# A change to a kernel

A Trainium2 kernel in raw Bass. Each change is traced through the code before it is run; then its result is given, and at the end why.

## The inputs

The reference program's inputs, by name, type and shape:

~~~text
L0_attn_x: float32 [1, 2048, 128]
L0_attn_Wq: float32 [128, 128]
L0_attn_bq: float32 [128]
L0_attn_Wk: float32 [128, 128]
L0_attn_bk: float32 [128]
L0_attn_Wv: float32 [128, 128]
L0_attn_bv: float32 [128]
L0_attn_q_conv: float32 [128, 4]
L0_attn_k_conv: float32 [128, 4]
L0_attn_v_conv: float32 [128, 4]
L0_attn_Wa: float32 [128, 16]
L0_attn_ba: float32 [16]
L0_attn_Wb: float32 [128, 16]
L0_attn_bb: float32 [16]
L0_attn_Wg: float32 [128, 128]
L0_attn_bg: float32 [128]
L0_attn_gn_scale: float32 [128]
L0_attn_gn_bias: float32 [128]
L0_attn_Wo: float32 [128, 128]
L0_attn_bo: float32 [128]
L0_ffn_Wr1: float32 [128, 64]
L0_ffn_br1: float32 [64]
L0_ffn_ln_scale: float32 [64]
L0_ffn_ln_bias: float32 [64]
L0_ffn_Wr2: float32 [64, 8]
L0_ffn_br2: float32 [8]
L0_ffn_W1: float32 [8, 128, 1024]
L0_ffn_b1: float32 [8, 1024]
L0_ffn_W2: float32 [8, 512, 128]
L0_ffn_b2: float32 [8, 128]
L1_attn_ln1_scale: float32 [128]
L1_attn_ln1_bias: float32 [128]
L1_attn_Wq: float32 [128, 16, 8]
L1_attn_bq: float32 [16, 8]
L1_attn_Wk: float32 [128, 16, 8]
L1_attn_bk: float32 [16, 8]
L1_attn_Wv: float32 [128, 16, 8]
L1_attn_bv: float32 [16, 8]
L1_attn_Wo: float32 [16, 8, 128]
L1_attn_bo: float32 [128]
L1_attn_ln2_scale: float32 [128]
L1_attn_ln2_bias: float32 [128]
L1_attn_W1: float32 [128, 512]
L1_attn_b1: float32 [512]
L1_attn_W2: float32 [512, 128]
L1_attn_b2: float32 [128]
L1_ffn_Win: float32 [128, 64]
L1_ffn_bin_: float32 [64]
L1_ffn_W1: float32 [64, 16]
L1_ffn_b1: float32 [64, 16]
L1_ffn_W2: float32 [64, 16]
L1_ffn_b2: float32 [64]
L1_ffn_Wout: float32 [64, 128]
L1_ffn_bout: float32 [128]
L2_attn_wq: float32 [128, 128]
L2_attn_wk: float32 [128, 128]
L2_attn_wv: float32 [128, 128]
L2_attn_wgq: float32 [128, 64]
L2_attn_wgk: float32 [128, 64]
L2_attn_wgv: float32 [128, 64]
L2_attn_r_out_w: float32 [64, 128]
L2_attn_gate_local_w: float32 [16, 8]
L2_attn_gate_remote_w: float32 [16, 8]
L2_attn_w_out: float32 [128, 128]
L2_ffn_W_r: float32 [128, 128]
L2_ffn_W_k: float32 [128, 128]
L2_ffn_W_v: float32 [128, 128]
L2_ffn_mu_r: float32 [128]
L2_ffn_mu_k: float32 [128]
L3_attn_Wq: float32 [128, 1024]
L3_attn_Wkv: float32 [128, 2048]
L3_attn_Wo: float32 [1024, 128]
L3_attn_bo: float32 [128]
L3_ffn_attn_nw: float32 [128]
L3_ffn_attn_nb: float32 [128]
L3_ffn_wg: float32 [128, 8]
L3_ffn_inter_w: float32 [8, 128, 512]
L3_ffn_inter_b: float32 [8, 512]
L3_ffn_output_w: float32 [8, 512, 128]
L3_ffn_output_b: float32 [8, 128]
L3_ffn_res_inter_w: float32 [128, 512]
L3_ffn_res_inter_b: float32 [512]
L3_ffn_res_output_w: float32 [512, 128]
L3_ffn_res_output_b: float32 [128]
L3_ffn_res_coef: float32 [128, 2]
~~~

## The kernel

This version passes the check below. Parts that the changes do not touch are left out, as marked.

~~~python
import math
from contextlib import ExitStack, contextmanager
import concourse.bass as bass
from concourse import mybir
F32 = mybir.dt.float32
ALU = mybir.AluOpType
ACT = mybir.ActivationFunctionType
AX = mybir.AxisListType
ds = bass.ds
P = 128
TOK = 2048
CH = 512
NCH = TOK // CH
NT = TOK // P
HEADS, HD = 16, 8
# ... lines 16 to 23 left out
def cs(c):
    return slice(c * CH, (c + 1) * CH)
@contextmanager
def stage(nc, *signals):
    sems = [nc.alloc_semaphore(f"{name}_{nc.next_id()}") for name in signals]
    with nc.Block() as block:
        yield (block, *sems)
    nc.clear_and_free_semaphores(sems)
    nc.all_engine_barrier()
# ... lines 33 to 45 left out
    at, n = {}, 0
# ... lines 47 to 49 left out
        at[name] = n
        n += rows
    return at, -(-n // P)
def constants(nc, m, inp, alloc, x_dram):
    at, tiles = row_of_vectors()
    m.at = at
# ... lines 56 to 66 left out
    with ExitStack() as own:
        rows = own.enter_context(sbuf(nc, "vector_rows", [P, tiles, P]))
        turned = own.enter_context(psum(nc, "vectors_turned", [P, tiles, CH]))
        with stage(nc, "rows_zeroed", "ones_set", "shaped", "rows_loaded", "vectors_turned", "cols_ready",
# ... lines 71 to 102 left out
            def load(eng, names):
                for name in names:
                    tile, r = divmod(at[name], P)
                    src = inp[name]
                    if len(src.shape) == 2:
                        src = src.rearrange("a b -> (a b)")
# ... lines 109 to 140 left out
        ps = own.enter_context(psum(nc, "x_turned", [P, NCH, CH]))
# ... lines 142 to 155 left out
        ps = own.enter_context(psum(nc, "y_turned", [P, NCH, CH]))
# ... lines 157 to 177 left out
def layernorm(nc, m, src, dst, eps, width=P, scale=None, bias=None, after=None, loads=()):
# ... lines 179 to 247 left out
SEG = 32
NSEG = TOK // SEG
PAIRS = SEG // 2
# ... lines 251 to 254 left out
    sb = lambda name, shape: own.enter_context(sbuf(nc, name, shape))
# ... lines 256 to 272 left out
        sb = lambda name, shape: own.enter_context(sbuf(nc, name, shape))
# ... lines 274 to 442 left out
        sb = lambda name, shape: own.enter_context(sbuf(nc, name, shape))
# ... lines 444 to 447 left out
        ps = own.enter_context(psum(nc, "proj", [P, 2, 4, CH]))
# ... lines 449 to 589 left out
def l0_recur(nc, m, r, w1, w2):
    with ExitStack() as own:
        sb = lambda name, shape: own.enter_context(sbuf(nc, name, shape))
# ... lines 593 to 601 left out
        half = lambda x: x[:].rearrange("p t k j -> p (t k j)").rearrange("p (j f) -> p j f", f=P)
# ... lines 603 to 613 left out
        with stage(nc, "z_set", "qa_ready", "bd_ready", "us_ready", "os_ready", "zs_ready", "zks_ready", "az_ready",
# ... lines 615 to 692 left out
            def _(pe):
# ... lines 694 to 700 left out
                def part(n):
# ... lines 702 to 796 left out
            def _(act):
# ... lines 798 to 802 left out
                def part(n):
# ... lines 804 to 849 left out
                def state_blocks(g):
# ... lines 851 to 856 left out
                    for h in range(HEADS):
                        act.activation(Sb[:, g % 2, :, h * HD:(h + 1) * HD], T[:, js(g), :], ACT.Copy,
                                       scale=m.head_ones[:, h * HD:h * HD + 1]).then_inc(s_blocks, 1)
# ... lines 860 to 944 left out
        sb = lambda name, shape: own.enter_context(sbuf(nc, name, shape))
# ... lines 946 to 949 left out
        ps = own.enter_context(psum(nc, "group_sums", [P, CH]))
# ... lines 951 to 997 left out
        sb = lambda name, shape: own.enter_context(sbuf(nc, name, shape))
# ... lines 999 to 1016 left out
def layer0(nc, m, inp):
    with ExitStack() as own:
        sb = lambda name, shape: own.enter_context(sbuf(nc, name, shape))
# ... lines 1020 to 1027 left out
        r.expert_rows = nc.dram_tensor(f"slots_out_{nc.next_id()}", [TILES * TILE, P], F32, kind="Internal").ap()
# ... lines 1029 to 1040 left out
ST = CAP // P
SLOTS = EXPERTS * CAP
DROPPED = float(2 * SLOTS)
def layer3_moe(nc, m, inp, r):
    with ExitStack() as own:
        sb = lambda name, shape: own.enter_context(sbuf(nc, name, shape))
        w1, w2 = sb("w_up3", [P, EXPERTS, FF]), sb("w_down3", [P, EXPERTS, FT, P])
        b2 = sb("b_down3", [P, EXPERTS, P])
        disp = nc.dram_tensor(f"dispatched_{nc.next_id()}", [SLOTS, P], F32, kind="Internal").ap()
        r.expert_rows = nc.dram_tensor(f"expert_rows_{nc.next_id()}", [SLOTS, P], F32, kind="Internal").ap()
# ... lines 1051 to 1058 left out
        sb = lambda name, shape: own.enter_context(sbuf(nc, name, shape))
# ... lines 1060 to 1222 left out
def moe_experts(nc, m, r, disp, w1, w2, b2, loaded, scattered):
    with ExitStack() as own:
        sb = lambda name, shape: own.enter_context(sbuf(nc, name, shape))
# ... lines 1226 to 1232 left out
        with stage(nc, "rows0", "rows1", "rows2", "rows3", "turned", "features", "up", "hidden", "down", "biased") as (
# ... lines 1234 to 1236 left out
            def _(sp):
                sp.wait_ge(scattered, 16 * NT)
                src = disp.rearrange("(n p) f -> p n f", p=P)
                for c in range(NCH):
                    sp.dma_start(slots[:, 4 * c:4 * c + 4, :], src[:, 4 * c:4 * c + 4, :]).then_inc(rows[c], 16)
                dst = r.expert_rows.rearrange("(e s p) f -> p e s f", s=ST, p=P)
                for e in range(EXPERTS):
                    sp.wait_ge(biased, e + 1)
                    sp.dma_start(dst[:, e, :, :], out[:, e, :, :]).then_inc(r.stored, 16)
                sp.wait_ge(r.stored, 16 * EXPERTS)
            @block.tensor
            def _(pe):
# ... lines 1249 to 1255 left out
                def down_of(e):
                    if e >= 2:
                        pe.wait_ge(biased, e - 1)
# ... lines 1259 to 1297 left out
def bias_out(dve, e, down, biased, dps, b2, out):
    dve.wait_ge(down, e + 1)
    dve.tensor_tensor(out[:, e, :, :], dps[:, e % 2, 0:CAP].rearrange("p (s f) -> p s f", f=P),
                      b2[:, e, :].unsqueeze(1).to_broadcast([P, ST, P]), ALU.add).then_inc(biased, 1)
def hidden_mlp_and_units(nc, m, w, src, base):
    FIRST = 3
    with ExitStack() as own:
        sb = lambda name, shape: own.enter_context(sbuf(nc, name, shape))
# ... lines 1306 to 1309 left out
        with stage(nc, "cleared", "up", "hidden", "down", "based", "added", "units_in", "units_ready", "relued", "summed",
# ... lines 1311 to 1313 left out
            def _(pe):
# ... lines 1315 to 1320 left out
                for c in range(NCH):
                    for f in range(FT):
                        if c:
                            pe.wait_ge(hidden, (c - 1) * FT + f + 1)
                        pe.matmul(ups[:, f, :], w.up[:, f * P:(f + 1) * P], src[:, cs(c)], start=True, stop=True).then_inc(up, 1)
# ... lines 1326 to 1383 left out
def layer1_attention(nc, m, inp):
    KEPS = 1e-3
    with ExitStack() as own:
        sb = lambda name, shape: own.enter_context(sbuf(nc, name, shape))
        y, q, xres = sb("l1_y", [P, TOK]), sb("phi_q", [P, TOK]), sb("x_res", [P, TOK])
        wq, wkv, wo, bkv = sb("w_q", [P, P]), sb("w_kv", [P, 2 * P]), sb("w_o", [P, P]), sb("b_kv", [1, 2 * P])
# ... lines 1390 to 1400 left out
        with ExitStack() as inner:
# ... lines 1402 to 1404 left out
            with stage(nc, "kv_tokens", "q_logits", "kv_raw", "k_ready", "v_ready", "kv_sum", "ones_set", "blocks", "q_ready",
# ... lines 1406 to 1409 left out
                def _(pe):
# ... lines 1411 to 1427 left out
                    for c in range(NCH):
                        pe.matmul(qps[:, c, :], wq[:], y[:, cs(c)], start=True, stop=True).then_inc(q_logits, 1)
# ... lines 1430 to 1456 left out
        with ExitStack() as inner:
# ... lines 1458 to 1460 left out
            with stage(nc, "num_ready", "den_ready", "logged", "inverted", "attn_ready", "projected", "res_ready", "res_biased") as (
                    block, num_ready, den_ready, logged, inverted, attn_ready, projected, res_ready, res_biased):
                @block.tensor
                def _(pe):
                    def project(c):
                        pe.wait_ge(attn_ready, c + 1)
                        if c >= 2:
                            pe.wait_ge(res_ready, c - 1)
                        pe.matmul(ops[:, c % 2, :], wo[:], q[:, cs(c)], start=True, stop=True).then_inc(projected, 1)
# ... lines 1470 to 1478 left out
                def _(act):
                    act.preload_act_table_set(LN_EXP)
                    for c in range(NCH):
# ... lines 1482 to 1484 left out
                        act.activation(inv[:, c, :], inv[:, c, :], ACT.Exp, scale=-1.0).then_inc(inverted, 1)
                @block.vector
                def _(dve):
                    def residual(c):
                        dve.wait_ge(projected, c + 1)
                        dve.scalar_tensor_tensor(out=xres[:, cs(c)], in0=ops[:, c % 2, :], scalar=m.col("L1_attn_bo"),
                                                 in1=m.xn[:, cs(c)], op0=ALU.add, op1=ALU.add).then_inc(res_ready, 1)
# ... lines 1492 to 1501 left out
        w.inp, w.out = sb("w_in", [P, 2, 2, w.U]), sb("w_out", [P, 2, P])
        w.w1, w.b1, w.w2 = sb("unit_w1", [P, w.INNER]), sb("unit_b1", [P, w.INNER]), sb("unit_w2", [P, w.INNER])
        w.ends = sb("unit_biases", [P, 2])
        half = lambda h: slice(h * w.U, (h + 1) * w.U)
# ... lines 1506 to 1514 left out
def layer2_ffn(nc, m, inp):
    with ExitStack() as own:
        sb = lambda name, shape: own.enter_context(sbuf(nc, name, shape))
# ... lines 1518 to 1524 left out
        ps = own.enter_context(psum(nc, "rk", [P, 4, CH]))
        vps = own.enter_context(psum(nc, "v", [P, 2, CH]))
        mus = ("L2_ffn_mu_r", "L2_ffn_mu_k")
        with stage(nc, "w_turned", "w_ready", "om_ready", "zeroed", "prev_ready", "first", "mixed", "r_logits", "k_logits",
# ... lines 1529 to 1558 left out
            def _(pool):
                pool.memset(prev[:, 0:1], 0.0).then_inc(zeroed, 1)
                pool.tensor_copy(prev[:, 1:TOK], m.xn[:, 0:TOK - 1]).then_inc(prev_ready, 1)
# ... lines 1562 to 1583 left out
WIN = 32
LAT, LH = 64, 8
NEG = -1e30
def l2_window(nc, m, inp, r):
# ... lines 1588 to 1590 left out
    with ExitStack() as own:
        sb = lambda name, shape: own.enter_context(sbuf(nc, name, shape))
# ... lines 1593 to 1596 left out
        wv = sb("w_v", [P, P])
# ... lines 1598 to 1608 left out
        with stage(nc, "padded", "k_cut", "masks_set", "v_zeroed", "q_masked", "x_copied", "v_raw", "scored",
# ... lines 1610 to 1624 left out
            def at(t, s, off):
                return t[:, s * KW + off:s * KW + off + KW] if isinstance(s, int) else t[:, ds(s * KW + off, KW)]
            G8 = [P, 8, KW]
            @block.gpsimd
            def _(pool):
                pool.memset(vm[:], 0.0).then_inc(v_zeroed, 1)
                pool.memset(xpad[:, 0:WIN], 0.0).then_inc(padded, 1)
                pool.tensor_copy(xpad[:, WIN:], m.xn[:]).then_inc(padded, 1)
# ... lines 1633 to 1635 left out
                for q in range(4):
                    part = mask[q * WIN:(q + 1) * WIN, :]
# ... lines 1638 to 1640 left out
                for q in range(4):
                    part = mask[q * WIN:(q + 1) * WIN, :]
# ... lines 1643 to 1649 left out
                def prepare(s, par):
                    if not before(s, 2):
                        pool.wait_ge(scored, s - 1)
                        pool.wait_ge(v_raw, s - 1)
# ... lines 1654 to 1672 left out
            def _(pe):
                pe.wait_ge(k_cut, 4)
                pe.wait_ge(padded, 3)
                def front(s, par):
# ... lines 1677 to 1684 left out
                    mm.then_inc(v_raw, 1)
# ... lines 1686 to 1690 left out
                    mm.then_inc(scored, 1)
# ... lines 1692 to 1716 left out
            def _(act):
                def exp(s, k):
                    act.wait_ge(less_max, s + 1)
                    act.activation(x[:, k], x[:, k], ACT.Exp).then_inc(exped, 1)
                def values(s, k):
                    if not before(s, 4):
                        act.wait_ge(out_raw, s - 3)
                    act.wait_ge(v_raw, s + 1)
                    for i in range(2):
                        rows = slice(64 * i, 64 * i + 64)
                        act.activation(vm[rows, k, :].rearrange("p (q n w e) -> p q n w e", q=2, w=4, e=HD)[:, :, 0:8, i, :],
                                       vps[rows, k % 2, 0:2 * P].rearrange("p (n q w e) -> p q n w e", q=2, w=2, e=HD)[:, :, :, i, :],
                                       ACT.Copy).then_inc(v_masked, 1)
                def pick(s, par):
                    act.wait_ge(out_raw, s + 1)
                    for a in range(4):
                        rows = slice(WIN * a, WIN * a + WIN)
                        act.activation(at(r.local, s, 0)[rows].rearrange("p (b i) -> p b i", b=2),
                                       ops[rows, par, 0:2 * P].rearrange("p (b a i) -> p b a i", b=2, a=4)[:, :, a, :],
                                       ACT.Copy).then_inc(local_ready, 1)
# ... lines 1737 to 1740 left out
                def body(s, k):
# ... lines 1742 to 1747 left out
                    act.activation(pt[:, par].rearrange("p a n -> p (a n)"), tps[:, par, :], ACT.Copy).then_inc(pt_ready, 1)
# ... lines 1749 to 1755 left out
            def _(dve):
# ... lines 1757 to 1759 left out
                def front(s, k):
# ... lines 1761 to 1763 left out
                    dve.wait_ge(scored, s + 1)
# ... lines 1765 to 1777 left out
                def middle(s, k):
                    dve.wait_ge(exped, s + 1)
# ... lines 1780 to 1792 left out
def l2_latent(nc, m, inp, r):
# ... lines 1794 to 1796 left out
    with ExitStack() as own:
        sb = lambda name, shape: own.enter_context(sbuf(nc, name, shape))
# ... lines 1799 to 1815 left out
        with stage(nc, "mask_set", "pooled", "kv_raw", "blocks", "q_raw", "q_ready", "scored", "shifted", "maxed",
# ... lines 1817 to 1836 left out
            def _(pool):
                pool.memset(lmask[:], 0.0).then_inc(mask_set, 1)
                pool.wait_ge(mask_set, 1)
                for q in range(4):
                    part = lmask[q * 32:(q + 1) * 32]
# ... lines 1842 to 1849 left out
            def _(pe):
# ... lines 1851 to 1855 left out
                def project(n):
                    if not before(n, 1):
                        pe.wait_ge(q_ready, n)
                    pe.matmul(qps[:, 0:P], wg[:, 0:2, :].rearrange("p a n -> p (a n)"), tile(m.xn, n), start=True, stop=True).then_inc(q_raw, 1)
                def score(n, par):
# ... lines 1861 to 1863 left out
                    pe.matmul(sps[:, par, :], gq[:, par, :], gk[:].rearrange("p h n -> p (h n)"), start=True, stop=True)\
                      .then_inc(scored, 1)
# ... lines 1866 to 1889 left out
            def _(act):
                def copy_q(n, par):
                    act.wait_ge(q_raw, n + 1)
                    if not before(n, 2):
                        act.wait_ge(scored, n - 1)
                    act.activation(gq[:, par, :], qps[:, 0:P], ACT.Copy).then_inc(q_ready, 1)
                def exp(n, k):
                    act.wait_ge(less_max, n + 1)
                    act.activation(x[:, k], x[:, k], ACT.Exp).then_inc(exped, 1)
                def body(n, k):
# ... lines 1900 to 1907 left out
                    act.activation(pt[:, par].rearrange("p a n -> p (a n)"), tps[:, par, :], ACT.Copy).then_inc(pt_ready, 1)
# ... lines 1909 to 1914 left out
            def _(dve):
                CHUNK = TOK // NL
                dve.tensor_reduce(pm[:], m.xn[:].rearrange("p (n c) -> p n c", c=CHUNK), AX.X, ALU.add).then_inc(pooled, 1)
# ... lines 1918 to 1936 left out
                def front(n, k):
# ... lines 1938 to 1941 left out
                    dve.wait_ge(scored, n + 1)
# ... lines 1943 to 1947 left out
                def middle(n, k):
                    dve.wait_ge(exped, n + 1)
# ... lines 1950 to 1968 left out
def layer2_attention(nc, m, inp):
    with ExitStack() as own:
        sb = lambda name, shape: own.enter_context(sbuf(nc, name, shape))
# ... lines 1972 to 1978 left out
        with ExitStack() as inner:
            r.k = inner.enter_context(sbuf(nc, "l2_k", [P, TOK]))
            with psum(nc, "qk_proj", [P, 2, NCH, CH]) as ps, stage(nc, "q_raw", "k_raw", "q_ready", "k_ready", "gates") as (
                    block, q_raw, k_raw, q_ready, k_ready, gates):
                @block.tensor
                def _(pe):
                    for c in range(NCH):
                        pe.matmul(ps[:, 0, c, :], w[:, 0, :], m.xn[:, cs(c)], start=True, stop=True).then_inc(q_raw, 1)
                        pe.matmul(ps[:, 1, c, :], w[:, 1, :], m.xn[:, cs(c)], start=True, stop=True).then_inc(k_raw, 1)
                @block.scalar
                def _(act):
                    for c in range(NCH):
                        act.wait_ge(q_raw, c + 1)
                        act.activation(r.q[:, cs(c)], ps[:, 0, c, :], ACT.Copy).then_inc(q_ready, 1)
                @block.vector
                def _(dve):
                    for i, name in enumerate(("L2_attn_gate_local_w", "L2_attn_gate_remote_w")):
                        dve.tensor_scalar(gate_w[:, i, :], m.head_ones[:], m.col(name), None, ALU.mult).then_inc(gates, 1)
                    for c in range(NCH):
                        dve.wait_ge(k_raw, c + 1)
# ... lines 1999 to 2005 left out
        with stage(nc, "logits", "gated", "rem_raw", "local_scaled", "rem_scaled", "mixed", "projected", "added") as (
                block, logits, gated, rem_raw, local_scaled, rem_scaled, mixed, projected, added):
            @block.tensor
            def _(pe):
                def project(c):
                    pe.wait_ge(mixed, c + 1)
                    if c >= 2:
                        pe.wait_ge(added, c - 1)
                    pe.matmul(ops[:, c % 2, :], w[:, 2, :], r.local[:, cs(c)], start=True, stop=True).then_inc(projected, 1)
                for c in range(NCH):
# ... lines 2016 to 2021 left out
                    if c:
                        project(c - 1)
                project(NCH - 1)
# ... lines 2025 to 2049 left out
F16 = mybir.dt.float16
def weave(a, b, early=0.0):
    out, i = [], 0
    for j, y in enumerate(b):
# ... lines 2054 to 2058 left out
def layer3_attention(nc, m, inp, r):
    H, DH = 16, 64
    SCALE, EPS = DH ** -0.5, 1e-8
    LIFT = 2.0 ** 14
    VW = 2 * DH + 1
    PAIRS = NT // 2
# ... lines 2065 to 2074 stand in the diff
    for p in range(2, NT + 2):
        for half in (1, 0):
            slot_of[p, half] = len(slots)
            slots.append((p, half))
    assert len(slots) % RING == 0
    for p in range(2):
        for half in (1, 0):
            slot_of[p, half] = slot_of[NT + p, half] - len(slots)
    def banks(p, half):
        s = slot_of[p, half] % RING
        return slice(2 * s, 2 * s + 2)
    exps_of = lambda p: (1, 0) if ORDER[p] >= NT // 2 else (0,)
# ... lines 2087 to 2089 left out
    def place(p):
        t = ORDER[p]
        return p // 2 % 2, (0 if p % 2 == 0 else ORDER[p - 1] + 1), t + 1
    held_by = lambda p: (p - 4, p - 3) if p in (0, 2) else (p - 4,)
    def wait(eng, sem, value):
        if not isinstance(value, int) or value > 0:
            eng.wait_ge(sem, value)
    def heads(eng, prologue, head, epilogue):
        prologue(lambda per_head, k, ahead=0: per_head * (ahead - 1) + k)
        def pair(i, first, last):
            for par in range(2):
                head(lambda per_head, k, ahead=0: i * (2 * per_head) + (par + ahead) * per_head + k,
                     par, i, first and par == 0, last and par == 1)
        for i in range(H // 2):
            pair(i, i == 0, i == H // 2 - 1)
        epilogue(lambda per_head, k, ahead=0: H * per_head + ahead * per_head + k)
    def heads_in_line(prologue, head, epilogue):
        prologue(lambda per_head, k, ahead=0: per_head * (ahead - 1) + k)
        for h in range(H):
            head(lambda per_head, k, ahead=0: (h + ahead) * per_head + k, h % 2, h, h == 0, h == H - 1)
        epilogue(lambda per_head, k, ahead=0: H * per_head + ahead * per_head + k)
    def shift(at, par, p, n=NT):
        d = p // n
        return (lambda per_head, k, ahead=0: at(per_head, k, ahead + d)), (par if d == 0 else 1 - par), p % n
    with ExitStack() as own:
        sb = lambda name, shape, dt=F32: own.enter_context(nc.sbuf_tensor(f"{name}_{nc.next_id()}", shape, dt))
# ... lines 2116 to 2124 stand in the diff
            pTh, pTl = sb("pT_high", [P, 2, BLOCKS, P], F16), sb("pT_low", [P, 2, BLOCKS, P], F16)
            tri = sb("past", [P, P])
            mx, bias = sb("half_max", [P, 2, 2]), sb("exp_bias", [P, NT])
            raw = sb("o_raw", [P, 2, NT, VW])
            den = sb("den", [P, 2, 2, NT])
# ... lines 2130 to 2140 stand in the diff
                turns_by = lambda p: 16 * (p // 4 + 1)
                PER_SLOT = NT // 4
                def turned_before(eng, turned, at, p):
                    for before in held_by(p):
                        now, _, b = shift(at, 0, before)
                        wait(eng, turned[b % 4], now(16 * PER_SLOT, turns_by(b)))
# ... lines 2147 to 2155 stand in the diff
                        wait(sp, summed, at(PAIRS, p // 2 + 1 - 2))
                        sp.dma_start_transpose(pTh[:, buf, b0:b0 + n, :], flat(ph[:, buf, b0:b0 + n, :]))\
                          .then_inc(high_turned[p % 4], 16)
                    def turn_low(at, p):
                        buf, b0, n = place(p)
                        wait(sp, p_low, at(NT, p + 1))
                        sp.dma_start_transpose(pTl[:, buf, b0:b0 + n, :], flat(pl[:, buf, b0:b0 + n, :]))\
                          .then_inc(low_turned[p % 4], 16)
                    def prologue(at):
                        sp.dma_start(wv[:], inp["L3_attn_Wkv"][:, ds(H * DH, H * DH)]).then_inc(wv_loaded, 16)
                        load(0)
                        load(1)
                    def head(at, par, h, first, last):
                        for p in range(NT):
                            if not first or p >= 1:
# ... lines 2171 to 2177 stand in the diff
                    heads_in_line(prologue, head, epilogue)
                @block.gpsimd
                def _(pool):
                    def finish(at, par, pair, piece):
                        n = slice(piece * NT // 2, (piece + 1) * NT // 2)
                        if piece == 0:
                            wait(pool, o_out, at(PAIRS, PAIRS))
                        part = lambda a: raw[:, par, n, a:a + DH]
                        pool.tensor_tensor(part(0), part(0), part(DH), ALU.add).then_inc(o_summed, 1)
                        wait(pool, o_summed, at(2, piece + 1))
                        wait(pool, den_inverted, at(1, 1))
                        pool.tensor_tensor(o_all[:, ds(pair, 1), n, par, :], part(0).unsqueeze(1),
                                           den[:, par, 1, n].unsqueeze(1).unsqueeze(3).to_broadcast([P, 1, NT // 2, DH]), ALU.mult)\
                            .then_inc(o_ready, 1)
                    def mask(at, p):
                        buf, b0, n = place(p)
                        wait(pool, exped, at(NEXP, exps_before(p + 1)))
                        diag = p32[:, buf, b0 + n - 1, :]
                        pool.tensor_tensor(diag, diag, tri[:], ALU.mult).then_inc(masked, 1)
                    def low(at, p):
                        buf, b0, n = place(p)
                        wait(pool, p_high, at(NT, p + 1))
                        turned_before(pool, low_turned, at, p)
                        pool.tensor_tensor(flat(pl[:, buf, b0:b0 + n, :]), flat(p32[:, buf, b0:b0 + n, :]),
                                           flat(ph[:, buf, b0:b0 + n, :]), ALU.subtract).then_inc(p_low, 1)
                    def prologue(at):
# ... lines 2204 to 2208 left out
                        pool.memset(tri[:], 1.0).then_inc(const_set, 1)
                        pool.memset(v2[:, :, :, 2 * DH:VW + 1], 1.0).then_inc(const_set, 1)
                        pool.wait_ge(const_set, 2)
                        pool.affine_select(out=tri[:], in_=tri[:], compare_op=ALU.is_ge, fill=0.0, base=0,
                                           pattern=[[-1, P]], channel_multiplier=1).then_inc(const_set, 1)
                        pool.wait_ge(const_set, 3)
                    def head(at, par, i, first, last):
                        for p in range(NT):
                            mask(at, p)
                            if not first or p >= 1:
                                low(*shift(at, par, p - 1)[::2])
# ... lines 2220 to 2222 left out
                    def epilogue(at):
                        low(*shift(at, 0, -1)[::2])
                        for piece in range(2):
                            finish(shift(at, 0, -1)[0], 1, H // 2 - 1, piece)
                    heads(pool, prologue, head, epilogue)
                @block.tensor
                def _(pe):
                    def free(at, p, half, first):
# ... lines 2231 to 2236 left out
                                slot, ahead = slot + len(slots), ahead - 1
                        p, half = slots[slot]
                        if first and ahead and p < NT:
                            return
                        now, _, p = shift(at, 0, p)
                        wait(pe, half_maxed, now(2 * NT, 2 * p + 2 - half, ahead))
# ... lines 2243 to 2257 stand in the diff
                    def scores(at, par, p, half):
# ... lines 2259 to 2272 stand in the diff
                    def add_up(at, par, pair, piece, pieces):
                        work = products(pair)
                        mine = work[piece * len(work) // pieces:(piece + 1) * len(work) // pieces]
                        for p, part, b in mine:
                            buf, b0, n = place(p)
                            if b == 0:
                                wait(pe, (high_turned, low_turned)[part][p % 4], at(16 * PER_SLOT, turns_by(p)))
                            if (p, part, b) == work[0]:
                                wait(pe, o_out, at(PAIRS, pair))
                                if pair == 0:
                                    wait(pe, const_set, 3)
                                    wait(pe, v_copied, at(4, 4))
                            mm = pe.matmul(o_pair[:, p % 2, 0:VW], (pTh, pTl)[part][:, buf, b0 + b, :], v2[:, par, b, 0:VW],
                                           start=(part == 0 and b == 0), stop=(part == 1 and b == n - 1))
                        if piece == pieces - 1:
                            mm.then_inc(summed, 1)
                    def head(at, par, i, first, last):
                        for s in range(PAIRS):
                            for i in range(2):
                                for half in (1, 0):
# ... lines 2293 to 2301 stand in the diff
                    def prologue(at):
                        pe.wait_ge(wv_loaded, 16)
                        for u in range(2 * NT):
                            if u >= 8:
                                pe.wait_ge(v_low, u - 7)
                            values(u // 2, u % 2, u % 8)
# ... lines 2308 to 2314 stand in the diff
                                    free(shift(at, 0, NT)[0], p, half, False)
                                scores(at, 1, NT + p, half)
                    def epilogue(at):
                        for pair in range(-LAG, 0):
                            now, v_par, k = shift(at, 0, pair, PAIRS)
                            add_up(now, v_par, k, 0, 1)
                    heads(pe, prologue, head, epilogue)
# ... lines 2322 to 2334 stand in the diff
                                       ACT.Copy).then_inc(v_high, 1)
                    def exp(at, p):
                        buf, b0, n = place(p)
                        wait(act, biased, at(NT, p + 1))
                        wait(act, p_low, at(NT, held_by(p)[-1] + 1))
                        for half in exps_of(p):
                            first, w = 8 * half, min(n - 8 * half, 8)
                            act.activation(flat(p32[:, buf, b0 + first:b0 + first + w, :]),
                                           flat(ps[:, banks(p, half), :])[:, 0:w * P], ACT.Exp,
                                           bias=bias[:, p:p + 1]).then_inc(exped, 1)
                    def copy_v(par, pair, piece):
                        n = slice(piece * NT // 4, (piece + 1) * NT // 4)
                        act.activation(v2[:, par, n, 0:2 * DH], v_all[:, pair, n, par, :] if isinstance(pair, int) else
                                       o_all[:, ds(pair, 1), n, par, :].bitcast(F16).rearrange("p o n d -> p (o n) d"), ACT.Copy)\
                           .then_inc(v_copied, 1)
                    def split(at, p):
                        buf, b0, n = place(p)
                        wait(act, masked, at(NT, p + 1))
                        turned_before(act, high_turned, at, p)
                        act.activation(flat(ph[:, buf, b0:b0 + n, :]), flat(p32[:, buf, b0:b0 + n, :]), ACT.Copy)\
                           .then_inc(p_high, 1)
                    def out(at, par, pair):
                        wait(act, summed, at(PAIRS, pair + 1))
                        if pair == 0:
                            wait(act, o_ready, at(2, -2))
                        act.activation(raw[:, par, 2 * pair:2 * pair + 2, :], o_pair[:, :, 0:VW], ACT.Copy).then_inc(o_out, 1)
                    def head(at, par, h, first, last):
                        for s in range(PAIRS):
                            exp(at, 2 * s)
                            if LAG < s <= LAG + 4 and not last:
                                if s == LAG + 1:
                                    wait(act, summed, at(PAIRS, 0))
                                copy_v(1 - par, h + par, s - LAG - 1)
                            if not first or s > LAG:
                                out(*shift(at, par, s - LAG - 1, PAIRS))
                            for i in range(2):
                                if i:
# ... lines 2372 to 2379 stand in the diff
                        for u in range(len(UNITS)):
                            high(at, 0, u, u % 8)
                        act.wait_ge(v_low, 2 * NT)
                        act.wait_ge(const_set, 2)
                        for piece in range(4):
                            copy_v(0, 0, piece)
                    def epilogue(at):
                        split(*shift(at, 0, -1)[::2])
                        for pair in range(-LAG - 1, 0):
                            out(*shift(at, 0, pair, PAIRS))
                    heads(act, prologue, head, epilogue)
# ... lines 2391 to 2406 stand in the diff
                                          v_all[:, 4 * g:4 * g + 4, n, :, 0:DH], ALU.subtract).then_inc(v_low, 1)
                    def maxima(at, p):
                        b = [banks(p, half) for half in range(2)]
                        now, _, p = shift(at, 0, p)
                        for half in (1, 0):
                            wait(dve, scored, now(2 * NT, 2 * p + 2 - half))
                            dve.tensor_reduce(mx[:, p % 2, half:half + 1], flat(ps[:, b[half], :]), AX.X, ALU.max, negate=True)\
                               .then_inc(half_maxed, 1)
                        wait(dve, half_maxed, now(2 * NT, 2 * p + 2))
                        wait(dve, exped, now(NEXP, exps_before(p + 1), -1))
                        dve.tensor_scalar(bias[:, p:p + 1], mx[:, p % 2, 0:1], mx[:, p % 2, 1:2], math.log(LIFT),
                                          ALU.min, ALU.add).then_inc(biased, 1)
                    def denominators(at, par):
                        wait(dve, o_out, at(PAIRS, PAIRS))
                        dve.tensor_scalar(den[:, par, 0, :], raw[:, par, :, 2 * DH], EPS * LIFT, None, ALU.add)\
                           .then_inc(den_set, 1)
                        wait(dve, den_set, at(1, 1))
                        dve.reciprocal(den[:, par, 1, :], den[:, par, 0, :]).then_inc(den_inverted, 1)
                    def head(at, par, i, first, last):
                        for s in range(PAIRS):
# ... lines 2427 to 2434 stand in the diff
                        for u in range(2 * NT):
                            values_low(u // 2, u % 2, u % 8)
                        for u in range(len(UNITS)):
                            low(at, 0, u, u % 8)
                        for p in range(2):
                            maxima(at, NT + p)
# ... lines 2441 to 2443 left out
        wo = own.enter_context(sbuf(nc, "w_o3", [P, H * DH // P, P]))
# ... lines 2445 to 2447 left out
        KT = H * DH // P
        load_all(nc, [(wo[:], inp["L3_attn_Wo"].rearrange("(k p) n -> p k n", p=P))])
        with stage(nc, "turned", "copied", "projected", "added") as (block, turned, copied, projected, added):
            @block.tensor
            def _(pe):
                def project(i):
                    c, k = divmod(i, KT)
                    pe.wait_ge(copied, i + 1)
                    pe.matmul(ops[:, c, :], wo[:, k, :], oT[:, i % 2, :], start=(k == 0), stop=(k == KT - 1)).then_inc(projected, 1)
                for i in range(NCH * KT):
# ... lines 2458 to 2460 left out
                    for n in range(4):
                        mm = pe.transpose(tps[:, i % 2, n * P:(n + 1) * P], o_all[:, k, ORDER.index(4 * c + n), :, :].rearrange("p r d -> p (r d)"), m.ident[:])
                    mm.then_inc(turned, 1)
                    if i:
                        project(i - 1)
                project(NCH * KT - 1)
            @block.scalar
            def _(act):
                for i in range(NCH * KT):
# ... lines 2470 to 2472 left out
                    act.activation(oT[:, i % 2, :], tps[:, i % 2, :], ACT.Copy).then_inc(copied, 1)
# ... lines 2474 to 2479 left out
def build(nc, inp, out):
    with ExitStack() as own:
        m = Named()
        alloc = lambda name, shape: own.enter_context(sbuf(nc, name, shape))
        m.x = alloc("x_features", [P, TOK])
        m.xn = alloc("xn_features", [P, TOK])
        constants(nc, m, inp, alloc, inp["L0_attn_x"])
        turn_in(nc, m)
        for branches in ((layer0,), (layer1_attention,), (layer2_attention, layer2_ffn)):
            layernorm(nc, m, m.x, m.xn, LN_EPS)
# ... lines 2490 to 2517 left out
~~~

## The check

Each version is built for the chip and then run in the instruction-level simulator with its race detector on. The run must end, and the outputs must be finite and agree with the reference within bounds. A version can fail by a data race, a semaphore race, a deadlock, NaN or inf, wrong values, a read of memory that it has not written, or a refusal by the build. The simulator fills memory that was never written with NaN and refuses most reads of bytes that still belong to an earlier tile.

## Change 1, to the kernel above

~~~diff
--- before.py
+++ after.py
@@ -2065,10 +2065,9 @@
     LAG = 2
     ORDER = [NT - 1 - p // 2 if p % 2 == 0 else p // 2 for p in range(NT)]
     BLOCKS = NT + 1
-    hi = slice(DH, P)
-    UNITS = [("k", 0), ("k", 1), ("k", 2), ("k", 3), ("q", 0), ("q", 3), ("q", 1), ("q", 2)]
-    unit_count = lambda u: u % NCH + 1
-    assert len(UNITS) == PAIRS
+    lo, hi = slice(0, DH), slice(DH, P)
+    UNITS = [0, 3, 1, 2]
+    UNIT_STEP = PAIRS // len(UNITS)
     UBANK, OBANK = 6, 7
     RING = 3
     slots, slot_of = [None], {}
@@ -2116,9 +2115,9 @@
         o_all = sb("o_all", [P, H // 2, NT, 2, DH])
         with ExitStack() as inner:
             sb = lambda name, shape, dt=F32: inner.enter_context(nc.sbuf_tensor(f"{name}_{nc.next_id()}", shape, dt))
-            wq, wk, wv = sb("w_q2", [P, 2, 2, DH]), sb("w_k2", [P, 2, 2, DH]), sb("w_v", [P, H * DH])
+            wkq, wv = sb("w_kq", [P, 2, 2, DH]), sb("w_v", [P, H * DH])
             v_all = o_all[:].bitcast(F16)
-            qs2, kh2, kl2 = (sb(n, [P, 2, TOK], F16) for n in ("q_pair", "k_high", "k_low"))
+            k2, qh2, ql2 = (sb(n, [P, 2, TOK], F16) for n in ("k_pair", "q_high", "q_low"))
             v2 = sb("v_pair", [P, 2, NT, VW + 1], F16)
             p32 = sb("p", [P, 2, BLOCKS, P])
             ph, pl = sb("p_high", [P, 2, BLOCKS, P], F16), sb("p_low", [P, 2, BLOCKS, P], F16)
@@ -2130,11 +2129,11 @@
             ps = inner.enter_context(psum(nc, "scores", [P, 8, CH]))
             flat = lambda x: x.rearrange("p b c -> p (b c)")
             o_pair = ps[:, OBANK, :].rearrange("p (r c) -> p r c", r=2)
-            with stage(nc, "wv_loaded", "w_loaded0", "w_loaded1", "const_set", "q_raw", "k_raw", "v_raw", "q_high", "q_low", "k_highs",
-                       "k_lows", "v_high", "v_low", "v_copied", "scored", "half_maxed", "biased", "exped", "masked",
+            with stage(nc, "wv_loaded", "w_loaded0", "w_loaded1", "const_set", "kq_raw", "v_raw", "q_high", "q_low", "k_high",
+                       "k_low", "v_high", "v_low", "v_copied", "scored", "half_maxed", "biased", "exped", "masked",
                        "p_high", "p_low", "hT0", "hT1", "hT2", "hT3", "lT0", "lT1", "lT2", "lT3",
                        "summed", "o_out", "den_set", "den_inverted", "o_summed", "o_ready") as (
-                    block, wv_loaded, w_loaded0, w_loaded1, const_set, q_raw, k_raw, v_raw, q_high, q_low, k_highs, k_lows, v_high, v_low,
+                    block, wv_loaded, w_loaded0, w_loaded1, const_set, kq_raw, v_raw, q_high, q_low, k_high, k_low, v_high, v_low,
                     v_copied, scored, half_maxed, biased, exped, masked, p_high, p_low,
                     hT0, hT1, hT2, hT3, lT0, lT1, lT2, lT3, summed, o_out, den_set, den_inverted, o_summed, o_ready):
                 high_turned, low_turned = (hT0, hT1, hT2, hT3), (lT0, lT1, lT2, lT3)
@@ -2147,9 +2146,8 @@
                 @block.sync
                 def _(sp):
                     def load(h):
-                        for dst, src in ((wq, inp["L3_attn_Wq"]), (wk, inp["L3_attn_Wkv"])):
-                            for r in range(2):
-                                sp.dma_start(dst[:, h % 2, r, :], src[:, ds(h * DH, DH)]).then_inc((w_loaded0, w_loaded1)[h % 2], 16)
+                        for r, src in enumerate((inp["L3_attn_Wkv"], inp["L3_attn_Wq"])):
+                            sp.dma_start(wkq[:, h % 2, r, :], src[:, ds(h * DH, DH)]).then_inc((w_loaded0, w_loaded1)[h % 2], 16)
                     def turn_high(at, p):
                         buf, b0, n = place(p)
                         wait(sp, p_high, at(NT, p + 1))
@@ -2171,7 +2169,7 @@
                                 turn_low(*shift(at, par, p - 1)[::2])
                             turn_high(at, p)
                             if p == 5 and not last and h + 2 < H:
-                                wait(sp, q_raw, at(NCH, NCH))
+                                wait(sp, kq_raw, at(NCH, NCH))
                                 load(h + 2)
                     def epilogue(at):
                         turn_low(*shift(at, 0, -1)[::2])
@@ -2243,15 +2241,13 @@
                         if half in exps_of(p):
                             wait(pe, exped, now(NEXP, exps_by(p, half), ahead))
                     def unit_free(at, u):
-                        kind = UNITS[u - 1][0]
-                        wait(pe, q_low if kind == "q" else k_lows, at(NCH, unit_count((u - 1) % PAIRS), 1 if u else 0))
+                        wait(pe, q_low, at(2 * NCH, 2 * u, 1))
+                        wait(pe, k_low, at(NCH, u, 1))
                     def project(at, par, u, b):
-                        kind, c = UNITS[u]
                         if u == 0:
-                            wait(pe, (w_loaded0, w_loaded1)[par], at(32, 64 - 32 * par, 1))
-                        w, done = (wq, q_raw) if kind == "q" else (wk, k_raw)
-                        pe.matmul(ps[:, b, :], w[:, par, :, :].rearrange("p r d -> p (r d)"), m.xn[:, cs(c)],
-                                  start=True, stop=True).then_inc(done, 1)
+                            wait(pe, (w_loaded0, w_loaded1)[par], at(16, 32 - 16 * par, 1))
+                        pe.matmul(ps[:, b, :], wkq[:, par, :, :].rearrange("p r d -> p (r d)"), m.xn[:, cs(UNITS[u])],
+                                  start=True, stop=True).then_inc(kq_raw, 1)
                     def values(n, g, b):
                         pe.matmul(ps[:, b, :], m.xn[:, n * P:(n + 1) * P], wv[:, g * CH:(g + 1) * CH],
                                   start=True, stop=True).then_inc(v_raw, 1)
@@ -2259,14 +2255,12 @@
                         b = banks(p, half)
                         now, par, p = shift(at, par, p)
                         if p == 0 and half == 1:
-                            wait(pe, k_lows, now(NCH, NCH))
-                            wait(pe, q_low, now(NCH, 2))
-                        if p == NT // 2 and half == 1:
-                            wait(pe, q_low, now(NCH, NCH))
-                        q = qs2[:, par, ORDER[p] * P:(ORDER[p] + 1) * P]
-                        for k, start in ((kh2, True), (kl2, False)):
+                            wait(pe, q_low, now(2 * NCH, 2 * NCH))
+                            wait(pe, k_low, now(NCH, NCH))
+                        tile = slice(ORDER[p] * P, (ORDER[p] + 1) * P)
+                        for q, start in ((qh2, True), (ql2, False)):
                             for i in range(2):
-                                mm = pe.matmul(ps[:, b.start + i, :], q, k[:, par, cs(2 * half + i)], start=start, stop=not start)
+                                mm = pe.matmul(ps[:, b.start + i, :], q[:, par, tile], k2[:, par, cs(2 * half + i)], start=start, stop=not start)
                         mm.then_inc(scored, 1)
                     def products(pair):
                         return [(p, part, b) for p in (2 * pair, 2 * pair + 1) for part in range(2) for b in range(ORDER[p] + 1)]
@@ -2293,9 +2287,9 @@
                                     if not (last and s == PAIRS - 1):
                                         free(at, 2 * s + 2 + i, half, first)
                                         scores(at, par, 2 * s + 2 + i, half)
-                                    if (i, half) == (0, 0) and not last:
-                                        unit_free(at, s)
-                                        project(at, 1 - par, s, UBANK)
+                                    if (i, half) == (0, 0) and s % UNIT_STEP == 0 and not last:
+                                        unit_free(at, s // UNIT_STEP)
+                                        project(at, 1 - par, s // UNIT_STEP, UBANK)
                                     if (i, half) != (0, 1) and (not first or s >= LAG):
                                         now, v_par, pair = shift(at, par, s - LAG, PAIRS)
                                         add_up(now, v_par, pair, 2 * i + 1 - half - 1, 3)
@@ -2308,7 +2302,6 @@
                         for u in range(len(UNITS)):
                             pe.wait_ge(v_low, 2 * NT - 7 + u)
                             project(at, 0, u, u % 8)
-                        pe.wait_ge(q_low, NCH)
                         for p in range(2):
                             for half in (1, 0):
                                 if (p, half) == (1, 0):
@@ -2322,13 +2315,11 @@
                 @block.scalar
                 def _(act):
                     def high(at, par, u, b):
-                        kind, c = UNITS[u]
-                        if kind == "q":
-                            wait(act, q_raw, at(NCH, unit_count(u), 1))
-                            act.activation(qs2[:, par, cs(c)], ps[:, b, :], ACT.Copy, scale=SCALE).then_inc(q_high, 1)
-                        else:
-                            wait(act, k_raw, at(NCH, unit_count(u), 1))
-                            act.activation(kh2[:, par, cs(c)], ps[:, b, :], ACT.Copy).then_inc(k_highs, 1)
+                        here = cs(UNITS[u])
+                        wait(act, kq_raw, at(NCH, u + 1, 1))
+                        for part in (hi, lo):
+                            act.activation(qh2[part, par, here], ps[hi, b, :], ACT.Copy, scale=SCALE).then_inc(q_high, 1)
+                        act.activation(k2[lo, par, here], ps[lo, b, :], ACT.Copy).then_inc(k_high, 1)
                     def values_high(n, g, b):
                         act.wait_ge(v_raw, 2 * n + g + 1)
                         act.activation(v_all[:, 4 * g:4 * g + 4, n, :, 0:DH], ps[:, b, :].rearrange("p (h r d) -> p h r d", r=2, d=DH),
@@ -2372,8 +2363,8 @@
                                     exp(at, 2 * s + 1)
                                 if not first or s + i:
                                     split(*shift(at, par, 2 * s + i - 1)[::2])
-                                if i and not last:
-                                    high(at, 1 - par, s, UBANK)
+                                if i and s % UNIT_STEP == 0 and not last:
+                                    high(at, 1 - par, s // UNIT_STEP, UBANK)
                     def prologue(at):
                         for u in range(2 * NT):
                             values_high(u // 2, u % 2, u % 8)
@@ -2391,16 +2382,13 @@
                 @block.vector
                 def _(dve):
                     def low(at, par, u, b):
-                        kind, c = UNITS[u]
-                        if kind == "q":
-                            wait(dve, q_high, at(NCH, unit_count(u), 1))
-                            low_part = qs2[hi, par, cs(c)]
-                            dve.scalar_tensor_tensor(out=low_part, in0=ps[hi, b, :], scalar=SCALE, in1=low_part,
+                        here = cs(UNITS[u])
+                        wait(dve, q_high, at(2 * NCH, 2 * u + 2, 1))
+                        for part in (hi, lo):
+                            dve.scalar_tensor_tensor(out=ql2[part, par, here], in0=ps[hi, b, :], scalar=SCALE, in1=qh2[hi, par, here],
                                                      op0=ALU.mult, op1=ALU.subtract).then_inc(q_low, 1)
-                        else:
-                            wait(dve, k_highs, at(NCH, unit_count(u), 1))
-                            dve.tensor_tensor(kl2[:, par, cs(c)], ps[:, b, :], kh2[:, par, cs(c)], ALU.subtract)\
-                               .then_inc(k_lows, 1)
+                        wait(dve, k_high, at(NCH, u + 1, 1))
+                        dve.tensor_tensor(k2[hi, par, here], ps[lo, b, :], k2[lo, par, here], ALU.subtract).then_inc(k_low, 1)
                     def values_low(n, g, b):
                         dve.wait_ge(v_high, 2 * n + g + 1)
                         dve.tensor_tensor(v_all[:, 4 * g:4 * g + 4, n, :, DH:2 * DH], ps[:, b, :].rearrange("p (h r d) -> p h r d", r=2, d=DH),
@@ -2427,8 +2415,8 @@
                             for i in range(2):
                                 if not (last and s == PAIRS - 1):
                                     maxima(at, 2 * s + 2 + i)
-                                if i and not last:
-                                    low(at, 1 - par, s, UBANK)
+                                if i and s % UNIT_STEP == 0 and not last:
+                                    low(at, 1 - par, s // UNIT_STEP, UBANK)
                             if s == 3 and not first:
                                 denominators(*shift(at, par, -1)[:2])
                     def prologue(at):
~~~

### Trace

Step 1. The diff in order.
- Constants: `UNITS = [0, 3, 1, 2]`, `UNIT_STEP = 8 // 4 = 2`, and `lo` is added beside `hi`. `unit_count` and its assert go.
- SBUF: `wq` and `wk` become one `wkq`; `qs2, kh2, kl2` become `k2, qh2, ql2`, same shapes.
- Semaphores: `q_raw`/`k_raw` merge into `kq_raw`; `k_highs`/`k_lows` become `k_high`/`k_low`.
- SP: `load` issues two DMAs per head instead of four; the reload waits on `kq_raw`.
- PE: `unit_free`, `project` and `scores` change; a unit is projected on even `s` only; the prologue loses `pe.wait_ge(q_low, NCH)`.
- ACT `high`: two q copies into `qh2`, one k copy into `k2[lo]`.
- DVE `low`: two q residuals into `ql2`, one k residual into `k2[hi]`.

Step 2. Arithmetic. `load` puts Wkv's k slice at r=0 and Wq at r=1. The stationary `"p r d -> p (r d)"` gives PSUM partitions 0-63 = k and 64-127 = q. `k2` holds kh in lo and kl in hi. `qh2` holds qh in both halves, and `ql2` holds ql in both. The two matmuls give qh·(kh+kl) + ql·(kh+kl). The old code gave (qh+ql)·kh + (qh+ql)·kl, the same four products. SCALE is applied once in each of qh and ql. The score shape stays 128 queries by 512 keys. Both `start=True` matmuls precede the two `stop=True` ones, each pair on its own bank. Units 0, 3, 1, 2 cover all 2048 tokens.

Step 3. Operand legality. `act.activation(qh2[lo...], ps[hi...])` reads partitions 64-127 and writes 0-63. `low` writes `ql2[lo]` from `ps[hi]` and `qh2[hi]`, and `k2[hi]` from `ps[lo]` and `k2[lo]`. Are the shifted halves refused? The Trainium skill's VectorE page ties the refusal to differing start partitions among SBUF inputs. Each new instruction has at most one SBUF input, and the output is not in that comparison. One PSUM input per instruction is within the PSUM page's limit. Outputs are fp16 in SBUF, so PSUM's narrow-write rule is not touched. Start partitions are 0 or 64, with 64 partitions each. Space shrinks by the removed weight tile.

Step 4. Weight semaphore. For head g, loads into buffer g%2 total 32·(g//2+1). The wait `at(16, 32 - 16 * par, 1)` in head h=g-1 is 16g+32-16(g%2). g=0: 32. g=1: 32. g=2: 64. g=15: 256, and buffer 1 received eight loads, 256. All counts are full, so two DMAs sharing a semaphore do no harm. Reload: at head h, SP waits `kq_raw` 4(h+1), so head h's four projections have read the buffer before h+2 overwrites it.

Step 5. Unit semaphores. Per unit `q_high` +2, `k_high` +1, `q_low` +2, `k_low` +1. Prologue `ahead=1` gives k itself: u=0 waits `kq_raw` 1, `q_high` 2, `k_high` 1; u=3 waits 4, 8, 4. Head 0 fills head 1: `unit_free(0)` wants `q_low` 8 and `k_low` 4, reached in the prologue; u=3 wants 14 and 7. Head 14, u=3: `q_low` 15·8+6=126, `k_low` 63, both met after u=2. Scores for the next head wait 8(h+2) and 4(h+2). `q_low` follows `q_high`, which covers both `qh2` copies; `k_low` follows `k_high`. Every operand half is therefore written and ordered before the matmul reads it.

Step 6. Does the last unit deadlock? Units run at s=0, 2, 4, 6. Scores of p=16 come at s=7, i=0. PE at s=6 issues scores 14, the unit, then scores 15. Scores (15,0) reuse the slot of (14,1), and ORDER[14]=8, so they need exp (14,1), which ACT issues at s=7 after `high` at s=6. That `high` needs `kq_raw`, already produced before scores 15. Its preceding `split` 12 needs the transpose of p=8, whose `summed` wait covers pairs up to 2, issued by PE at s=4. ACT reaches exp 14, DVE finishes maxima 15, then runs `low`, which frees scores 16. No cycle appears among the printed waits.

Step 7. Buffer reuse. `high` writes `qh2[1-par]` and `k2[1-par]`, read by scores of head h-1. ACT has already waited `biased` for head h, which follows DVE's `scored` waits, and PE completes matmuls in order. `low` on DVE has itself waited on those `scored` values.

Step 8. PSUM sharing inside a unit. DVE waits only `q_high` 2u+2 and may read `ps[hi, b]` while ACT's third copy reads `ps[lo, b]`. Is that a bank collision? ACT is in quadrants 0-1 and DVE in 2-3. The PSUM page states that different quadrants of one bank may be accessed together, measured clean. DVE's read of `ps[lo, b]` waits `k_high`.

Step 9. The removed prologue coverage. Value unit v uses bank v%8, so banks 4-7 were last used by v=28..31. Eight projections formerly waited `v_low` up to 32; four now wait 25..28. With `slots = [None]` plus 32 entries, length 33, slot_of(16,1)=29, so slot_of(0,1)=-4 and the ring slot is 2: banks 4, 5. The first score therefore writes banks read by DVE's values_low 28 and 29, with `v_low` waited only to 28. What orders it? `scores` waits `q_low` 8 and `k_low` 4. DVE issues all 32 `values_low` before any `low`. VectorE is strict FIFO, and its page says the next op does not start until the pipe empties, so `q_low` 8 arrives after reads 28 and 29. ACT's reads of those banks precede through `v_high`. A detector that ignored in-order completion would object, but the passing code already lets the last of four score matmuls signal for the others on PE.

Step 10. Banks 6 and 7. Before the first head-0 projection on bank 6, prologue scores (1,0) reuse (0,1). ORDER[0]=15 makes `free` wait for `exped`. ACT passed `act.wait_ge(v_low, 2*NT)` before any exp, so values 30 and 31 are closed. Bank 7 additionally follows `v_copied`. The prologue banks 0-3 are closed by `q_low` 8 and `k_low` 4.

Step 11. Weighing. Counts, formula and issue order close. The riskiest access is the first score's write of banks 4 and 5. It is closed by `wait(pe, q_low, now(2 * NCH, 2 * NCH))` together with VectorE order; a stricter detector would make it a data race. Next is the same-bank, different-quadrant read. The forecast is a pass.

Verdict before the run: it passes the check (chance of passing: 77 in 100).

### Result

The version passed the check. It also gave the right result on a Trainium2 chip.

## Why change 1 passed

A near version failed with a data race:

~~~text
PsumBankConflict: PSUM bank conflict (core 0): DVE READ(scores_9972) and the earlier Activation READ(scores_9972) both use PSUM bank 0, partitions 64-95, and nothing orders them: the earlier instruction is Activation instruction #1073 and engine DVE is only synchronized with Activation instructions through #1072.
Prior Instruction I-21089 : ACT Activation out=[dt.float16@q_high_9959_set:[[4096, 64], [1, 512]]] in=[dt.float32@scores_9972_set+262144:[[4096, 64], [1, 512]], 0, 0.125, 0] func=ActivationFunctionType.Copy  update:S[q_high_9979]++1
[cut]
~~~

From that version to this one:

~~~diff
--- before.py
+++ after.py
@@ -2243,4 +2243,5 @@
                     def unit_free(at, u):
                         wait(pe, q_low, at(2 * NCH, 2 * u, 1))
+                        wait(pe, k_low, at(NCH, u, 1))
                     def project(at, par, u, b):
                         if u == 0:
@@ -2256,4 +2257,5 @@
                         if p == 0 and half == 1:
                             wait(pe, q_low, now(2 * NCH, 2 * NCH))
+                            wait(pe, k_low, now(NCH, NCH))
                         tile = slice(ORDER[p] * P, (ORDER[p] + 1) * P)
                         for q, start in ((qh2, True), (ql2, False)):
@@ -2316,7 +2318,7 @@
                         here = cs(UNITS[u])
                         wait(act, kq_raw, at(NCH, u + 1, 1))
-                        act.activation(k2[lo, par, here], ps[lo, b, :], ACT.Copy).then_inc(k_high, 1)
                         for part in (hi, lo):
                             act.activation(qh2[part, par, here], ps[hi, b, :], ACT.Copy, scale=SCALE).then_inc(q_high, 1)
+                        act.activation(k2[lo, par, here], ps[lo, b, :], ACT.Copy).then_inc(k_high, 1)
                     def values_high(n, g, b):
                         act.wait_ge(v_raw, 2 * n + g + 1)
@@ -2382,10 +2384,10 @@
                     def low(at, par, u, b):
                         here = cs(UNITS[u])
-                        wait(dve, k_high, at(NCH, u + 1, 1))
-                        dve.tensor_tensor(k2[hi, par, here], ps[lo, b, :], k2[lo, par, here], ALU.subtract).then_inc(k_low, 1)
-                        wait(dve, q_high, at(2 * NCH, 2 * u + 1, 1))
+                        wait(dve, q_high, at(2 * NCH, 2 * u + 2, 1))
                         for part in (hi, lo):
                             dve.scalar_tensor_tensor(out=ql2[part, par, here], in0=ps[hi, b, :], scalar=SCALE, in1=qh2[hi, par, here],
                                                      op0=ALU.mult, op1=ALU.subtract).then_inc(q_low, 1)
+                        wait(dve, k_high, at(NCH, u + 1, 1))
+                        dve.tensor_tensor(k2[hi, par, here], ps[lo, b, :], k2[lo, par, here], ALU.subtract).then_inc(k_low, 1)
                     def values_low(n, g, b):
                         dve.wait_ge(v_high, 2 * n + g + 1)
~~~

The easiest place to break is inside one unit. ACT's `high` reads `ps[hi, b]` twice, once per `part in (hi, lo)`, and DVE's `low` then reads the same quadrants of the same bank. The PSUM page says two engines on one bank and 32-partition quadrant collide, reads against reads included.

The line that prevents this is `wait(dve, q_high, at(2 * NCH, 2 * u + 2, 1))`: 2 for unit 0, 8 for unit 3, so both q copies have finished. The third copy reads only `ps[lo, b]`, partitions 0-63, while DVE reads 64-127. `wait(dve, k_high, ...)` precedes DVE's read of `ps[lo, b]`.

The near version waited `2 * u + 1`, which covers only the first q copy. Its message fits: partitions 64-95 of bank 0, scale 0.125, and an output on `q_high` with no partition offset, so the `lo` copy, Activation #1073. DVE was synchronized only through #1072. Bank 0 points to the prologue's unit 0; later units would likely conflict too, but were not reported.

Moving the k residual last makes `k_low` the final release. The added `k_low` waits in `unit_free` and `scores` cover it. Dropping them alone was not run.

The trace in hindsight. The forecast was right. Step 8, with the counts of step 5 ("covers both `qh2` copies"), decided it, though step 8 never says outright that the second `ps[hi, b]` read was the danger.

Step 9 is false in "the next op does not start until the pipe empties". The VectorE page adds that an op that is not held starts earlier. Strict FIFO still stands there, and the pass shows the checker accepts `q_low` 8 and `k_low` 4 together as covering the reads of value units 28 and 29. The chip's right result is one observation, not proof of that order.

Step 10 rests on the wait on `exped` in `free`, which the diff prints; its count `exps_by` and a part of `free` are left out. The pass settles, for the checker, the different-quadrant reads of step 8 and the shifted-partition operands of step 3.

To carry over. When a producer engine gains a second read of a PSUM region before handing it over, recount the consumer's wait so that it covers the last read in that bank and quadrant, not only the copy whose data the consumer needs.
